# A change to a kernel

A Trainium2 kernel in raw Bass. Each change is traced through the code before it is run; then its result is given, and at the end why.

## The inputs

From the reference program:

~~~python
kernel_name = 'mk_gnn_resnorm_d2_gnn_r8_50df99'
~~~

The reference program's inputs, by name, type and shape:

~~~text
x: float32 [12500, 128]
src: int32 [200000]
dst: int32 [200000]
edge_attr_128: float32 [200000, 128]
edge_weight: float32 [200000]
L0_gnn_w: float32 [128, 128]
L0_gnn_b: float32 [128]
L1_gnn_u: float32 [1, 128]
L1_gnn_W1: float32 [256, 256]
L1_gnn_b1: float32 [256]
L1_gnn_W2: float32 [128, 256]
L1_gnn_b2: float32 [128]
~~~

## The kernel

This version passes the check below. Parts that the changes do not touch are left out, as marked.

~~~python
from collections import namedtuple
from contextlib import ExitStack
from math import ceil, floor, sqrt
import numpy as np
import concourse.bass as bass
from concourse import mybir
F32 = mybir.dt.float32
BF16 = mybir.dt.bfloat16
F16 = mybir.dt.float16
I32 = mybir.dt.int32
ALU = mybir.AluOpType
ACT = mybir.ActivationFunctionType
AX = mybir.AxisListType
P = 128
SLOTS = 4
GROUP = P * SLOTS
EPS = 1e-5
HEAD = 123
EARLY = 8
# ... lines 20 to 31 stand in the diff
TILE_NODES = 22.5
A_HALF = REACH + OVERHANG
NEAR = 32
# ... lines 35 to 38 left out
CHECKED_SLOT = 18
LAST_TILES = 10
# ... lines 41 to 47 stand in the diff
def wait_apart(engine, semaphore, count, waited):
    engine.wait_ge(semaphore, count)
    if not isinstance(count, int):
        engine.sem_inc(waited, 1)
def build(nc, x, src, src_tail, dst, dst_tail, weight, weight_tail, attr, w0, b0, w1, b1, w2, b2, out):
    N, D = x.shape
    E = attr.shape[0]
    HID = b1.shape[0] * b1.shape[1]
    HALVES = HID // P
    assert D == P and HALVES == 2
    FULL = E // GROUP
    TAIL = (E - FULL * GROUP) // SLOTS
    NG = FULL + 1
# ... lines 61 to 65 left out
    NS = NG - HEAD
    TILES = HEAD * SLOTS
    assert TILES <= 512
    BLOCKS = -(-N // P)
    LAST_ROWS = N - (BLOCKS - 1) * P
    UNITS = -(-BLOCKS // UNIT)
# ... lines 72 to 82 left out
    def most(g):
        return min(N - 1, ceil(middle(g) + sqrt(spread_2(g)) + 1))
# ... lines 85 to 88 left out
    BOUND = SPAN * ceil((most(HEAD) + CHUNK) / SPAN)
# ... lines 90 to 92 left out
        at = u * SPAN
# ... lines 94 to 116 left out
        return sum(1 for i in range(NS) if least(HEAD + i) < end)
    def attr_needed(end):
        return sum(1 for a in range(HEAD) if least(a) < end)
# ... lines 120 to 132 left out
        return sum(X_LOAD for slot in x_part_at if slot <= i - 2) // 2
    LAST_SLOT = NS - LAST_TILES
    def beside(capacity):
        products, tiles_of, seq, half_of, done, slots = [], [], [], {}, [], {}
        filling, at, since = [None, None], {}, {}
        low, high, c, h, left, lane_left = 0, CHUNKS - 1, None, 0, 0.0, 0.0
        for i in range(NS):
            first = len(seq)
# ... lines 141 to 180 left out
    products_in, tiles_in, tile_seq, half_of, chunk_seq, chunk_slot = beside(hi)
# ... lines 182 to 196 left out
    for k in range(1, LAPS + 1):
        edge = BOUND + k * RS
        if edge < N:
            merge_slot[max(i for i in range(NS) if least(HEAD + i) < edge) + 2] = k
    assert all(i <= NS for i in merge_slot)
    def complete(u):
        end = min(N, (u + 1) * SPAN)
        at = [sparse_needed(end)]
# ... lines 205 to 227 stand in the diff
        count += 1
        sparse_count.append(count)
        if attr_of(i - 1) is not None:
            count += 1
            attr_count.append(count)
# ... lines 233 to 238 left out
    def counts_for(u):
        end = min(N, (u + 1) * SPAN)
        need = [0]
        if sparse_needed(end):
            need.append(sparse_count[sparse_needed(end) - 1])
        if u * SPAN < BOUND:
            need.append(attr_count[attr_needed(end) - 1])
            need += [chunk_count[c] for c in chunks_needed(u)]
        need += [n for k, n in merge_count.items() if BOUND + k * RS < end]
        return max(need)
# ... lines 249 to 259 left out
    with ctx:
        def sbuf(name, shape, dtype=F32):
            return ctx.enter_context(nc.sbuf_tensor(name, shape, dtype))
        def psum(name):
            return ctx.enter_context(nc.psum_tensor(name, [P, 512], F32))
        def sem(name):
            return ctx.enter_context(nc.semaphore(name))
# ... lines 267 to 287 left out
        ident = sbuf("ident", [P, P])
# ... lines 289 to 292 left out
        w0_sb = sbuf("w0_sb", [P, D])
        w1_sb = sbuf("w1_sb", [P, 2, HID])
        b1_sb = sbuf("b1_sb", [P, HALVES])
        w2_sb = sbuf("w2_sb", [P, HALVES, D])
# ... lines 297 to 305 stand in the diff
        tables = sbuf("tables", [P, max(TILES, NS)], I32)
# ... lines 307 to 324 left out
        spot = temp("spot", [P, 10])
        row0 = temp("row0", [P, P])
        bias = temp("bias", [P, 2, D])
# ... lines 328 to 330 left out
        dst_t = temp("dst_t", [P, NG, SLOTS])
        base_t = temp("base_t", [P, NG, SLOTS])
# ... lines 333 to 341 left out
        ones = temp("ones", [P, P])
        lap = temp("lap", [P, 2, NG])
        drift = temp("drift", [P, 6, NG])
        base_lap = temp("base_lap", [P, NS])
        widest = temp("widest", [P, 64])
# ... lines 347 to 352 left out
        A = big[:, BLOCKS * D:BLOCKS * D + 2 * BLOCKS * A_HALF].rearrange("p (k h a) -> p k h a", k=2, a=A_HALF)
# ... lines 354 to 356 left out
        wide_unit = scratch[:, SPAN:3 * SPAN].rearrange("p (k n) -> p k n", k=2)
# ... lines 358 to 363 left out
        near_ps = psum("near_ps")
# ... lines 365 to 372 stand in the diff
        first_dst_loaded = sem("first_dst_loaded")
# ... lines 374 to 407 left out
        attr_loaded = [sem(f"attr_loaded{i}") for i in range(ATTR_RING)]
# ... lines 409 to 434 left out
        x1T_copied = sem("x1T_copied")
        h_ready = sem("h_ready")
# ... lines 437 to 443 stand in the diff
        wide_step = sem("wide_step")
# ... lines 445 to 454 left out
        FIRST_COLS = slice(HEAD_COLS, HEAD_COLS + EARLY * SLOTS)
        X_LOADS = X_PARTS + 1
# ... lines 457 to 463 stand in the diff
        weights = plane_w[:, :].rearrange("p (g s) -> p g s", s=SLOTS)
# ... lines 465 to 470 left out
        def attr_loads(i):
            if i < EARLY:
                return 1
# ... lines 474 to 502 stand in the diff
        def loaded(engine, table, at, n, most_of):
            return nc.values_load_multi_w_load_instructions(
                table[0:1, at:at + n], engines=[engine.engine], min_val=0, max_val=most_of,
                skip_runtime_bounds_check_because="the tables are clamped where they are made")[1]
        def shifts_of(engine):
# ... lines 508 to 516 left out
        def _(sp):
# ... lines 518 to 522 left out
            def load_attr(i):
                to, semaphore = attr_sb[:, i % ATTR_RING, :, :], attr_loaded[i % ATTR_RING]
                if i < EARLY:
                    sp.dma_start(to.rearrange("p s d -> p (s d)"), attr_groups[HEAD + i]).then_inc(semaphore, 16)
                    return
                for c in range(SLOTS):
                    n = lines(i, c) // SLOTS
                    if HEAD + i < FULL:
                        sp.dma_start(to[:, c, :], by_tile[HEAD + i, c]).then_inc(semaphore, 16)
# ... lines 532 to 541 left out
            def load_x(k):
# ... lines 543 to 554 left out
                if k == X_PARTS - 1:
                    sp.dma_start(x_res[0:LAST_ROWS, BLOCKS - 1, :], x[(BLOCKS - 1) * P:N, :]).then_inc(x_loaded, 16)
            def store(u):
# ... lines 558 to 567 stand in the diff
                    a = attr_of(i)
                    if a is not None and a + HEAD_ATTR_RING < HEAD:
                        load_head_attr(a + HEAD_ATTR_RING)
                    j = i + ATTR_RING
                    if j < NS:
                        if HEAD + j == FULL:
                            sp.wait_ge(tail_zeroed, 2)
                        load_attr(j)
                    if i in x_part_at:
                        load_x(x_part_at[i])
                if i - 7 in unit_at:
# ... lines 579 to 585 stand in the diff
                    sp.dma_start(attr_sb[:, 0, :, :].rearrange("p s d -> p (s d)"),
# ... lines 587 to 597 left out
                with sp.Fori(0, UNITS - 1) as u:
                    sp.wait_ge(s_ready[0], UNITS + u)
                    sp.dma_start(wide_x, x[bass.ds(u * SPAN, SPAN), :].rearrange("(c p) d -> p c d", p=P)
                                 ).then_inc(wide_x_loaded, 16)
                    store(wide_unit_of(u))
                last = (UNITS - 1) * SPAN
                sp.wait_ge(s_ready[0], 2 * UNITS - 1)
# ... lines 605 to 612 stand in the diff
            pool.iota(spot_i[:, 0:1], pattern=[[1, 1]], base=0, channel_multiplier=1).then_inc(consts_ready, 1)
            def gather(i):
                wait(pool, near_ready, i - ROWS_RING + 1)
# ... lines 616 to 623 left out
            for i in range(EARLY):
                gather(i)
            pool.wait_ge(src_ready, SLOTS)
            for i in range(EARLY, NS):
# ... lines 628 to 634 stand in the diff
                                                bass.IndirectOffsetOnAxis(ap=wide_src[0:n, s:s + 1], axis=0)
# ... lines 636 to 639 left out
                pool.wait_ge(wide_loaded, 64 * NG)
                wide_gather(TAIL)
        @block.vector
        def _(dve):
            steps = [0]
            def step(instruction):
                steps[0] += 1
                instruction.then_inc(setup_step, 1)
                dve.wait_ge(setup_step, steps[0])
# ... lines 649 to 654 left out
            V.memset(bias[:, :, :], 0.0).then_inc(rows_zeroed, 1)
# ... lines 656 to 672 left out
            V.tensor_scalar(four[:, :], iota[:, 0:NEAR], spot[:, 1:2], None, ALU.is_equal).then_inc(spots_ready, 1)
            def make_onehot(i):
                wait(dve, near_ready, i - 1)
# ... lines 676 to 683 left out
            def make_place(i):
                wait(dve, group_ready, i - 1)
# ... lines 686 to 688 left out
            V.tensor_copy(dst_t[:, HEAD:HEAD + EARLY, :], first_dst_i[:, :, :]).then_inc(first_ready, 1)
            dve.wait_ge(first_ready, 1)
# ... lines 691 to 698 stand in the diff
            V.tensor_copy(ramp[:, :], iota_i[:, 0:COUNT])
# ... lines 700 to 736 left out
            def find_head_locals():
# ... lines 738 to 743 left out
                step(V.tensor_tensor(local_t[:, :, :], dst_t[:, 0:HEAD, :], base_t[:, 0:HEAD, :], ALU.subtract))
                step(V.tensor_copy(attr_base_i[:, :], lap[32:33, 0, 0:HEAD]))
            def find_laps():
                V.tensor_scalar(base_lap[:, 0:NS - EARLY], base_t[:, HEAD + EARLY:NG, 0], spot[:, 6:7], None, ALU.is_ge
                                ).then_inc(laps_ready, 1)
# ... lines 749 to 755 stand in the diff
                dve.wait_ge(head_src_ready, SLOTS)
                step(V.tensor_copy(block_i[:, :, :], src_t[:, :, :]))
                step(V.tensor_single_scalar(block_i[:, :, :], block_i[:, :, :], 7, ALU.arith_shift_right))
                step(V.tensor_copy(block_t[:, :, :], block_i[:, :, :]))
                step(V.scalar_tensor_tensor(lane_t[:, :, :], block_t[:, :, :], float(-P), src_t[:, :, :], ALU.mult,
                                            ALU.add))
# ... lines 762 to 830 left out
            def check_windows():
# ... lines 832 to 835 left out
                step(V.tensor_tensor(over, f3, rest, ALU.mult))
                step(V.scalar_tensor_tensor(over, over, -94531.0, square, ALU.mult, ALU.add))
                step(too_wide(over, 100))
                n = kinds[0]
                step(V.tensor_tensor(widest[:, 0:n], widest[:, 0:n], limit[:, 0:n], ALU.is_gt))
# ... lines 841 to 847 stand in the diff
            def zero_tail():
                i = NS - 1
                at = lines(i, 2)
                for ring, buffer in ((ATTR_RING, attr_sb), (ROWS_RING, rows)):
                    V.memset(buffer[:, i % ring, 2:4, :], 0.0).then_inc(tail_zeroed, 1)
            def make_keys(k):
                t = tile_seq[k]
                g, s = t // SLOTS, t % SLOTS
                wait(dve, tile_ready, first_piece[max(0, k - TILE_RING + 1)])
# ... lines 857 to 862 left out
            def add_tile(k, at):
# ... lines 864 to 866 left out
                to = A[:, half_of[chunk_of[t]], :, bass.ds(at, 1)].rearrange("p h a -> p (h a)")
                dve.wait_ge(tile_copied, first_piece[k] + 1)
                wait(dve, tile_added, added_through[k] - 1)
                V.tensor_tensor(to, to, tile_ps[first_piece[k] % TILE_BANKS][:, 0:BLOCKS], ALU.add
                                ).then_inc(tile_added, 1)
            def add_group(i, base):
                w = window(HEAD + i)
                to = area[:, :, bass.ds(base, w)]
                dve.wait_ge(group_ready, i + 1)
                wait(dve, units_zeroed, zeroed_before(i))
                wait(dve, sums_added, sparse_count[i] - 1)
                V.tensor_tensor(to, to, group_ps[:, 0:2 * P].rearrange("p (k w) -> p k w", k=2)[:, :, 0:w],
                                ALU.add).then_inc(sums_added, 1)
            def add_head_attr(a, base):
                to = area[:, 1, bass.ds(base, NEAR)]
                dve.wait_ge(sums_added, attr_count[a] - 1)
                V.tensor_tensor(to, to, group_ps[:, 2 * P:2 * P + NEAR], ALU.add).then_inc(sums_added, 1)
            def make_chunk_place(c):
                wait(dve, chunk_placed, products_before[c])
                V.tensor_scalar(chunk_places[:, :], iota[:, 0:CHUNK], chunk_spot[:, c:c + 1], None, ALU.is_equal
                                ).then_inc(chunk_place_ready, 1)
            def add_chunk(c):
                base, = loaded(dve, chunk_base_i, c, 1, BOUND - CHUNK)
                to = area[:, 0, bass.ds(base, CHUNK)]
                dve.wait_ge(chunk_placed, products_before[c] + 1)
                dve.wait_ge(sums_added, chunk_count[c] - 1)
                V.tensor_tensor(to, to, group_ps[:, CHUNK_AT:CHUNK_AT + CHUNK], ALU.add).then_inc(sums_added, 1)
            def merge(k):
                n = merge_count[k]
                to, over = area[:, :, BOUND:BOUND + P], area[:, :, BOUND + RS:BOUND + RS + P]
                dve.wait_ge(sums_added, n - 2)
                V.tensor_tensor(to, to, over, ALU.add).then_inc(sums_added, 1)
                dve.wait_ge(sums_added, n - 1)
                V.memset(over, 0.0).then_inc(sums_added, 1)
            def blocks(ps, u):
                return ps[:, 0:u.nb * P].rearrange("p (c d) -> p c d", d=P)
            def find_moments(layer, u):
                dve.wait_ge(s_ready[layer], u.before + 1)
# ... lines 905 to 907 left out
                wait_apart(dve, stats_ready[layer], u.before + 1, dve_waited)
# ... lines 909 to 911 left out
            def normalise(layer, u, to, semaphore):
                dve.wait_ge(deviation_ready[layer], u.before + 1)
                V.reciprocal(deviation[:, layer, 1, 0:u.nb], deviation[:, layer, 0, 0:u.nb]
                             ).then_inc(inverse_ready[layer], 1)
                dve.wait_ge(inverse_ready[layer], u.before + 1)
# ... lines 917 to 920 left out
            def residual_0(u):
                wait(dve, x2_ready, u.through)
                dve.wait_ge(z_ready, u.before + 1)
                V.scalar_tensor_tensor(u.s1[:, 0:u.nb, :], blocks(u.ps[0], u), 0.0, u.x, ALU.max, ALU.add
                                       ).then_inc(s_ready[0], 1)
# ... lines 926 to 938 stand in the diff
            shift_for = shifts_of(dve)
            dve.wait_ge(area_zeroed, 1)
            for i in range(SLOTS_ALL):
                if i + 1 < NS:
# ... lines 943 to 950 stand in the diff
                if 0 <= j < NS:
                    if j % 4 == 0:
                        bases = loaded(dve, base_i, j, min(4, NS - j), BOUND + RS - 1)
                    add_group(j, bases[j % 4])
                    a = attr_of(j)
                    if a is not None:
# ... lines 957 to 997 left out
                    keep_wide()
# ... lines 999 to 1006 stand in the diff
                    residual_0(unit(unit_at[i - 1]))
                if i < NS:
                    for k in range(*tiles_in[i]):
                        while made < TILES and made < k + TILE_RING:
                            make_keys(made)
                            made += 1
# ... lines 1013 to 1019 stand in the diff
                dve.wait_ge(wide_zeroed, 1)
# ... lines 1021 to 1043 left out
                def dense(u, unit_u, loads):
                    dve.wait_ge(h_ready, 2 * UNITS + 2 * u)
                    V.tensor_copy(wide_unit[:, :, 0:unit_u.nb * P],
                                  wide_sums[:, :, bass.ds(unit_u.first, unit_u.nb * P)]).then_inc(wide_staged, 1)
# ... lines 1048 to 1056 left out
        def _(act):
            S = nc.scalar
            S.dma_start(first_dst_i[:, :, :].rearrange("p g s -> p (g s)"), dst[:, FIRST_COLS]
                        ).then_inc(first_dst_loaded, 16)
            S.dma_start(plane_i[:, 1, 0:MAIN], dst).then_inc(dst_loaded, 16)
            act.wait_ge(planes_zeroed, 1)
            S.dma_start(plane_i[0:TAIL, 1, MAIN:], dst_tail).then_inc(dst_loaded, 16)
# ... lines 1064 to 1068 left out
            S.dma_start(plane_w[:, 0:MAIN], weight).then_inc(weight_loaded, 16)
            S.dma_start(plane_w[0:TAIL, MAIN:], weight_tail).then_inc(weight_loaded, 16)
# ... lines 1071 to 1077 left out
            def copy_near(i):
                act.wait_ge(near_ready, i + 1)
                wait(act, group_ready, i - 1)
# ... lines 1081 to 1083 left out
            def copy_tile(k, at):
                t = tile_seq[k]
                c = chunk_of[t]
                for piece, (node, n) in enumerate(pieces(t)):
# ... lines 1088 to 1090 left out
                    if piece == 0:
                        wait(act, tile_copied, v)
                        if starts_chunk(t):
                            wait(act, chunk_ready, products_freeing[c])
                    product = tile_ps[v % TILE_BANKS][:, 0:n * BLOCKS].rearrange("p (a h) -> p h a", h=BLOCKS)
                    S.activation(A[:, half_of[c], :, bass.ds(at + (node + skip), n - skip)], product[:, :, skip:n],
                                 ACT.Copy).then_inc(tile_copied, 1)
            def deviate(layer, u):
                act.wait_ge(moments_ready[layer], u.before + 1)
                S.activation(deviation[:, layer, 0, 0:u.nb], moments[:, layer, 0:u.nb, 1], ACT.Sqrt, bias=eps[:, :]
                             ).then_inc(deviation_ready[layer], 1)
# ... lines 1102 to 1112 stand in the diff
                             ).then_inc(units_zeroed, 1)
            act.wait_ge(rows_zeroed, 1)
            for k in range(2):
                ins = S.activation(area[:, k, :], zero[:, 0:1].to_broadcast([P, AREA]), ACT.Copy)
# ... lines 1117 to 1119 left out
            for sb, dram in ((w0_sb[:, :], w0), (w1_sb[:, :, :], w1), (b1_sb[:, :], b1), (w2_sb[:, :, :], w2)):
                S.dma_start(sb, dram).then_inc(params_loaded, 16)
            for r in range(PARTS):
                at = slice(NEAR * r, NEAR * r + 1)
                S.dma_start(bias[at, 0, :], b0.rearrange("d o -> o d")).then_inc(params_loaded, 16)
                S.dma_start(bias[at, 1, :], b2).then_inc(params_loaded, 16)
# ... lines 1126 to 1153 left out
            def copy_chunk(c):
                act.wait_ge(chunk_ready, products_before[c] + 1)
                wait(act, chunk_placed, products_before[c])
                S.activation(chunk_staged[:, :], chunk_ps[:, 0:D], ACT.Copy).then_inc(chunk_copied, 1)
            shift_for = shifts_of(act)
            for i in range(SLOTS_ALL):
# ... lines 1160 to 1185 left out
                    zero_half(0)
                if i + 1 in chunk_in:
# ... lines 1188 to 1198 stand in the diff
                            act.wait_ge(shifts_ready, 1)
                        if k in first_of_half:
                            act.wait_ge(A_zeroed, first_of_half[k])
# ... lines 1202 to 1216 stand in the diff
                dense(wide_unit_of(UNITS - 1, 2))
        @block.tensor
        def _(pe):
            T = nc.tensor
# ... lines 1221 to 1227 stand in the diff
                for c in range(SLOTS):
                    ins = T.matmul(base_ps[c][:, 0:NG], row0[:, :], dst_t[:, :, c], start=True, stop=True)
# ... lines 1230 to 1241 stand in the diff
                pe.wait_ge(near_copied, i + 1)
# ... lines 1243 to 1245 left out
                T.matmul(group_ps[:, P:P + w], staged[:, b, 0, :], places[:, b, 0:w], start=True, stop=True)
# ... lines 1247 to 1256 left out
            def near(i):
                b = i % 2
                pe.wait_ge(onehot_ready, i + 1)
                wait(pe, near_copied, i)
                pe.wait_ge(attr_loaded[i % ATTR_RING], attr_count_of(i))
# ... lines 1262 to 1277 left out
            def tile(k):
                pe.wait_ge(keys_ready, k + 1)
                for piece, (node, n) in enumerate(pieces(tile_seq[k])):
                    v = first_piece[k] + piece
                    if v >= TILE_BANKS:
                        pe.wait_ge(tile_copied, v - TILE_BANKS + 1)
                        wait(pe, tile_added, added_through[place_of_piece[v - TILE_BANKS]])
# ... lines 1285 to 1289 left out
            def contract(c, lo, hi):
                if lo == 0 and hi > 0:
                    pe.wait_ge(tile_copied, first_piece[last_place[c] + 1])
                    pe.wait_ge(tile_added, added_through[last_place[c]])
                    wait(pe, chunk_copied, products_before[c])
# ... lines 1295 to 1302 left out
            def z(u):
                wait(pe, sums_added, u.need)
                wait(pe, s_ready[1], u.through)
                for c in range(u.nb):
                    to = u.ps[0][:, c * P:(c + 1) * P]
# ... lines 1308 to 1315 stand in the diff
            def x1_transposed(u):
                pe.wait_ge(x1_ready, u.before + 1)
                wait(pe, hT_ready, HALVES * u.through)
# ... lines 1319 to 1337 stand in the diff
                                       stop=(k == HALVES - 1))
                ins.then_inc(y_ready, 1)
            for i in range(SLOTS_ALL):
# ... lines 1341 to 1353 left out
                if i < NS:
                    (c, lo, hi), (first, end) = products_in[i], tiles_in[i]
                    shares = max(1, end - first)
                    for k in range(shares):
                        contract(c, lo + (hi - lo) * k // shares, lo + (hi - lo) * (k + 1) // shares)
                        if first + k < end:
                            tile(first + k)
                if i in unit_at:
# ... lines 1362 to 1374 stand in the diff
                    with pe.Fori(0, WINDOWS) as v:
# ... lines 1376 to 1386 left out
                def dense(u, unit_u):
# ... lines 1388 to 1394 stand in the diff
                dense(UNITS - 1, wide_unit_of(UNITS - 1, 2))
# ... lines 1396 to 1406 left out
    hid, both = L1_gnn_W1.shape
# ... lines 1408 to 1425 left out
~~~

## The check

Each version is built for the chip and then run in the instruction-level simulator with its race detector on. The run must end, and the outputs must be finite and agree with the reference within bounds. A version can fail by a data race, a semaphore race, a deadlock, NaN or inf, wrong values, a read of memory that it has not written, or a refusal by the build. The simulator fills memory that was never written with NaN and refuses most reads of bytes that still belong to an earlier tile.

## Change 1, to the kernel above

~~~diff
--- before.py
+++ after.py
@@ -20,12 +20,12 @@
 LAG = 10
 UNIT = 3
 SPAN = UNIT * P
-RS = 3 * SPAN
+RS = 4 * SPAN
 ROWS_RING = 5
 ATTR_RING = 4
 HEAD_ATTR_RING = 2
 TILE_RING = 3
-TILE_BANKS = 3
+TILE_BANKS = 4
 CHUNK = 64
 REACH = 63
 OVERHANG = 9
@@ -41,7 +41,7 @@
 X_LOAD = 7
 X_EARLY = 5
 X_SLOTS = (9, 20)
-Unit = namedtuple("Unit", "before through stored need first nb sums0 sums1 x s1 x1 x1T hT x2 ps")
+Unit = namedtuple("Unit", "before through stored store need first nb sums0 sums1 x s1 x1 x1T hT x2 ps")
 def wait(engine, semaphore, count):
     if not isinstance(count, int) or count > 0:
         engine.wait_ge(semaphore, count)
@@ -205,23 +205,33 @@
         if u * SPAN < BOUND:
             at += [attr_needed(end) + LAG] + [chunk_slot[c] for c in chunks_needed(u)]
         return max(at + [i for i, k in merge_slot.items() if BOUND + k * RS < end]) + 1
-    order = sorted(range(UNITS), key=lambda u: (complete(u), u))
-    z_slot, set_of = {}, {}
-    at, open_from = 0, [0, max(chunk_slot.values()) + 1]
-    for u in order[:-1]:
-        k = min(range(2), key=lambda k: max(open_from[k], complete(u), at + 1))
-        z_slot[u] = at = max(open_from[k], complete(u), at + 1)
-        set_of[u], open_from[k] = k, at + 5
-    assert order[-1] == UNITS - 1
-    z_slot[UNITS - 1], set_of[UNITS - 1] = at + 2, 2
-    used_through = {u: max((k + 1 for k, v in enumerate(order[:order.index(u)]) if set_of[v] == set_of[u] % 2), default=0)
+    def latest(u):
+        return min((i - 5 for i in range(NS) if most(HEAD + i) + P > u * SPAN + RS), default=None
+                   ) if u * SPAN >= BOUND else None
+    last_for = {u: latest(u) for u in range(UNITS)}
+    order, z_slot, set_of = [], {}, {}
+    i, open_from = 0, [0, max(chunk_slot.values()) + 1]
+    while len(order) < UNITS - 1:
+        k = min(range(2), key=lambda k: open_from[k])
+        ready = [u for u in range(UNITS - 1) if u not in z_slot and complete(u) <= i]
+        soon = [u for u in range(UNITS) if u not in z_slot and last_for[u] is not None and complete(u) < i + 6]
+        pick = [u for u in ready if last_for[u] is not None] or [
+            u for u in ready if all(last_for[w] >= i + 6 for w in soon)]
+        if open_from[k] <= i and pick:
+            u = min(pick, key=lambda u: (last_for[u] or NS, complete(u)))
+            order.append(u)
+            z_slot[u], set_of[u], open_from[k] = i, k, i + 6
+        i += 1
+    z_slot[UNITS - 1], set_of[UNITS - 1] = max(i + 1, complete(UNITS - 1)), 2
+    order.append(UNITS - 1)
+    used_through = {u: max((k + 1 for k, v in enumerate(order[:order.index(u)]) if set_of[v] == set_of[u]), default=0)
                     for u in order}
     SLOTS_ALL = max(z_slot.values()) + 8
     unit_at = {i: u for u, i in z_slot.items()}
     zeroed = [u for u in range(UNITS) if u * SPAN >= BOUND and u * SPAN + RS < N]
     def zeroed_before(i):
         n = sum(1 for u in zeroed if most(HEAD + i) + P > u * SPAN + RS)
-        assert all(z_slot[u] + 4 < i + 1 for u in zeroed[:n])
+        assert all(z_slot[u] + 5 < i + 1 for u in zeroed[:n])
         return n
     count, sparse_count, attr_count, chunk_count, merge_count = 0, [], [], {}, {}
     for i in range(1, NS + 1):
@@ -297,9 +307,7 @@
         bias_parts = sbuf("bias_parts", [P, 2, D], BF16)
         s1 = sbuf("s1", [P, UNIT, D])
         x1 = sbuf("x1", [P, UNIT, D])
-        x1T = sbuf("x1T", [P, SPAN])
         hT = sbuf("hT", [P, HALVES, SPAN])
-        x2 = sbuf("x2", [P, UNIT, D])
         stats = sbuf("stats", [P, 2, UNIT, 6])
         moments = sbuf("moments", [P, 2, UNIT, 2])
         deviation = sbuf("deviation", [P, 2, 2, UNIT])
@@ -365,8 +373,9 @@
         group_ps = psum("group_ps")
         tile_ps = [psum(f"tile_ps{i}") for i in range(TILE_BANKS)]
         chunk_ps = psum("chunk_ps")
-        dense_ps = [psum("dense_ps0"), psum("dense_ps1")]
-        base_ps = [*tile_ps, chunk_ps]
+        dense_ps = psum("dense_ps")
+        base_ps = tile_ps
+        assert TILE_BANKS == SLOTS
         CHUNK_AT = 2 * P + NEAR
         consts_ready = sem("consts_ready")
         first_src_loaded = sem("first_src_loaded")
@@ -437,7 +446,7 @@
         hT_ready = sem("hT_ready")
         y_ready = sem("y_ready")
         x2_ready = sem("x2_ready")
-        x2_stored = sem("x2_stored")
+        x2_stored = [sem(f"x2_stored{i}") for i in range(3)]
         wide_zeroed = sem("wide_zeroed")
         wide_loaded = sem("wide_loaded")
         wide_gathered = sem("wide_gathered")
@@ -457,7 +466,8 @@
         def x_loads_for(blocks):
             k = -(-blocks // X_LOAD)
             return k + 1 if k == X_PARTS else k
-        STORES = 16 * (UNITS + 1)
+        STORES = [16 * sum(1 for u in order if set_of[u] == k) for k in range(3)]
+        STORES[2] += 16
         by_tile = attr[0:FULL * GROUP, :].rearrange("(g c t s) d -> g c s t d", c=SLOTS, t=NEAR, s=SLOTS)
         tail_by_tile = attr[FULL * GROUP:E, :].rearrange("(t s) d -> s t d", s=SLOTS)
         planes = plane_i[:, :, :].rearrange("p k (g s) -> p k g s", s=SLOTS)
@@ -474,29 +484,35 @@
             return SLOTS if HEAD + i < FULL else SLOTS * sum(1 for c in range(SLOTS) if lines(i, c))
         def attr_count_of(i):
             return 16 * sum(attr_loads(j) for j in range(i % ATTR_RING, i + 1, ATTR_RING))
-        buffers = (s1, x1, x1T, hT, x2, dense_ps)
+        buffers = (s1, x1, s1[:, :, :].rearrange("p c d -> p (c d)"), hT, x1, [dense_ps] * 5)
         free = big[:, BLOCKS * D:BLOCKS * D + 6 * SPAN]
         late_buffers = (*(free[:, SPAN * k:SPAN * (k + 1)].rearrange("p (c d) -> p c d", d=D) for k in range(2)),
                         free[:, 2 * SPAN:3 * SPAN],
                         free[:, 3 * SPAN:5 * SPAN].rearrange("p (k n) -> p k n", k=HALVES),
-                        free[:, 5 * SPAN:6 * SPAN].rearrange("p (c d) -> p c d", d=D), [*tile_ps, chunk_ps])
+                        free[:, 5 * SPAN:6 * SPAN].rearrange("p (c d) -> p c d", d=D), [*tile_ps, tile_ps[0]])
         last_buffers = (attr_sb[:, 0, 0:2, :], attr_sb[:, 0, 2:4, :], attr_sb[:, 1, :, :].rearrange("p c d -> p (c d)"),
                         attr_sb[:, 2, :, :].rearrange("p (k c) d -> p k (c d)", k=HALVES), attr_sb[:, 3, :, :],
-                        [near_ps, group_ps, *dense_ps])
-        assert ATTR_RING == 4 and TILE_BANKS == 3
+                        [near_ps, group_ps, chunk_ps, near_ps, group_ps])
+        assert ATTR_RING == 4 and TILE_BANKS == 4
         def unit(u):
             nb = min(UNIT, BLOCKS - u * UNIT)
             at = home(u)
             before = order.index(u)
             through = used_through[u]
-            return Unit(before, through, 16 * before if through else 0, counts_for(u), u * SPAN, nb,
+            stored = 16 * sum(1 for v in order[:before] if set_of[v] == set_of[u])
+            return Unit(before, through, stored, x2_stored[set_of[u]], counts_for(u), u * SPAN, nb,
                         area[:, 0, at:at + nb * P], area[:, 1, at:at + nb * P], x_res[:, u * UNIT:u * UNIT + nb, :],
                         *(buffers, late_buffers, last_buffers)[set_of[u]])
         def wide_unit_of(u, nb=UNIT):
-            return Unit(UNITS + u, UNITS + u, STORES + 16 * u, 0, u * SPAN, nb, wide_unit[:, 0, 0:nb * P],
+            return Unit(UNITS + u, UNITS + u, STORES[0] + 16 * u, x2_stored[0], 0, u * SPAN, nb, wide_unit[:, 0, 0:nb * P],
                         wide_unit[:, 1, 0:nb * P], wide_x[:, 0:nb, :], *buffers)
         def hidden_bank(u, k):
-            return u.ps[len(u.ps) - HALVES + k][:, 0:u.nb * P]
+            return u.ps[2 + k][:, 0:u.nb * P]
+        def apart(u, k):
+            return all(u.ps[2 + k] is not bank for bank in u.ps[:2])
+        def wait_for_stores(engine):
+            for k in range(3):
+                engine.wait_ge(x2_stored[k], STORES[k])
         def of_wide(engine):
             engine.wait_ge(wide_known, 1)
             return engine.value_load(wide_i[0:1, 0:1], min_val=0, max_val=1)
@@ -558,10 +574,10 @@
                 sp.wait_ge(x2_ready, u.before + 1)
                 if u.nb == UNIT:
                     sp.dma_start(out[bass.ds(u.first, SPAN), :].rearrange("(c p) d -> p c d", p=P), u.x2[:, :, :]
-                                 ).then_inc(x2_stored, 16)
+                                 ).then_inc(u.store, 16)
                     return
-                sp.dma_start(out[u.first:u.first + P, :], u.x2[:, 0, :]).then_inc(x2_stored, 16)
-                sp.dma_start(out[u.first + P:N, :], u.x2[0:LAST_ROWS, 1, :]).then_inc(x2_stored, 16)
+                sp.dma_start(out[u.first:u.first + P, :], u.x2[:, 0, :]).then_inc(u.store, 16)
+                sp.dma_start(out[u.first + P:N, :], u.x2[0:LAST_ROWS, 1, :]).then_inc(u.store, 16)
             for i in range(SLOTS_ALL):
                 if i < NS:
                     sp.wait_ge(near_ready, i + 1)
@@ -579,7 +595,7 @@
                     store(unit(unit_at[i - 7]))
             wide = of_wide(sp)
             with sp.If(wide > 0):
-                sp.wait_ge(x2_stored, STORES)
+                wait_for_stores(sp)
                 sp.sem_inc(wide_summed, 1)
                 with sp.Fori(0, FULL) as g:
                     sp.wait_ge(wide_summed, 1 + g * WINDOWS)
@@ -605,8 +621,8 @@
                 sp.dma_start(wide_x[:, 0, :], x[last:last + P, :]).then_inc(wide_x_loaded, 16)
                 sp.dma_start(wide_x[0:LAST_ROWS, 1, :], x[last + P:N, :]).then_inc(wide_x_loaded, 16)
                 store(wide_unit_of(UNITS - 1, 2))
-                sp.wait_ge(x2_stored, 2 * STORES)
-            sp.wait_ge(x2_stored, STORES)
+                sp.wait_ge(x2_stored[0], STORES[0] + 16 * (UNITS + 1))
+            wait_for_stores(sp)
         @block.gpsimd
         def _(pool):
             pool.iota(iota_i[:, :], pattern=[[1, max(COUNT, 512)]], base=0, channel_multiplier=0).then_inc(consts_ready, 1)
@@ -628,7 +644,7 @@
                 gather(i)
             wide = of_wide(pool)
             with pool.If(wide > 0):
-                pool.wait_ge(x2_stored, STORES)
+                wait_for_stores(pool)
                 def wide_gather(n):
                     for s in range(SLOTS):
                         pool.indirect_dma_start(rows[0:n, 0, s, :], None, x,
@@ -691,8 +707,8 @@
             V.tensor_copy(place_s[:, 0:EARLY], spot[:, 1:2].to_broadcast([P, EARLY]))
             dve.wait_ge(first_spread, 1)
             V.tensor_tensor(local_s[:, 0:EARLY, :], dst_t[:, HEAD:HEAD + EARLY, :],
-                            dense_ps[0][:, 0:EARLY].unsqueeze(2).to_broadcast([P, EARLY, SLOTS]), ALU.subtract)
-            step(V.tensor_scalar(lap[0:1, 0, 0:EARLY], dense_ps[0][0:1, 0:EARLY], 0.0, float(BOUND + RS - 1), ALU.max,
+                            dense_ps[:, 0:EARLY].unsqueeze(2).to_broadcast([P, EARLY, SLOTS]), ALU.subtract)
+            step(V.tensor_scalar(lap[0:1, 0, 0:EARLY], dense_ps[0:1, 0:EARLY], 0.0, float(BOUND + RS - 1), ALU.max,
                                  ALU.min))
             make_onehot(0)
             V.tensor_copy(base_i[:, 0:EARLY], lap[0:1, 0, 0:EARLY]).then_inc(first_bases, 1)
@@ -749,7 +765,7 @@
             def make_bases():
                 dve.wait_ge(laps_summed, 1)
                 at = lap[0:1, 1, 0:NS - EARLY]
-                step(V.tensor_tensor(at, dense_ps[1][0:1, 0:NS - EARLY], base_t[0:1, HEAD + EARLY:NG, 0], ALU.add))
+                step(V.tensor_tensor(at, chunk_ps[0:1, 0:NS - EARLY], base_t[0:1, HEAD + EARLY:NG, 0], ALU.add))
                 step(V.tensor_scalar(at, at, 0.0, float(BOUND + RS - 1), ALU.max, ALU.min))
                 step(V.tensor_copy(base_i[:, EARLY:NS], at))
             def make_tables():
@@ -841,7 +857,7 @@
                 V.tensor_reduce(widest[:, 63:64], widest[:, 0:n], axis=AX.X, op=ALU.max).then_inc(widest_ready, 1)
             def keep_wide():
                 dve.wait_ge(widest_summed, 1)
-                step(V.tensor_scalar(widest[0:1, 62:63], dense_ps[0][0:1, 0:1], 0.5, None, ALU.is_ge))
+                step(V.tensor_scalar(widest[0:1, 62:63], dense_ps[0:1, 0:1], 0.5, None, ALU.is_ge))
                 V.tensor_copy(wide_i[0:1, :], widest[0:1, 62:63]).then_inc(wide_known, 1)
                 dve.wait_ge(wide_known, 1)
                 V.memset(x_res[:, BLOCKS - 1, :], 0.0).then_inc(temps_done, 1)
@@ -926,13 +942,13 @@
                 find_moments(0, u)
             def residual_1(u):
                 dve.wait_ge(y_ready, u.before + 1)
-                V.tensor_tensor(u.s1[:, 0:u.nb, :], blocks(u.ps[0], u), u.x1[:, 0:u.nb, :], ALU.add
+                V.tensor_tensor(u.s1[:, 0:u.nb, :], blocks(u.ps[4], u), u.x1[:, 0:u.nb, :], ALU.add
                                 ).then_inc(s_ready[1], 1)
                 find_moments(1, u)
             def norm_0(u):
+                wait(dve, u.store, u.stored)
                 normalise(0, u, u.x1, x1_ready)
             def norm_1(u):
-                wait(dve, x2_stored, u.stored)
                 normalise(1, u, u.x2, x2_ready)
             made = 0
             bases = attr_bases = None
@@ -943,8 +959,8 @@
                     make_onehot(i + 1)
                 if i < NS:
                     make_place(i)
-                if i - 6 in unit_at:
-                    norm_1(unit(unit_at[i - 6]))
+                if i - 7 in unit_at:
+                    norm_1(unit(unit_at[i - 7]))
                 if i - 2 in unit_at:
                     norm_0(unit(unit_at[i - 2]))
                 j = i - 1
@@ -999,8 +1015,8 @@
                 if i == NS - 1 - max(ROWS_RING, ATTR_RING) + 1:
                     dve.wait_ge(near_ready, NS - min(ROWS_RING, ATTR_RING))
                     zero_tail()
-                if i - 5 in unit_at:
-                    residual_1(unit(unit_at[i - 5]))
+                if i - 6 in unit_at:
+                    residual_1(unit(unit_at[i - 6]))
                 if i - 1 in unit_at:
                     if unit_at[i - 1] == order[0]:
                         dve.wait_ge(x_loaded, 16 * X_LOADS)
@@ -1013,7 +1029,7 @@
                         add_tile(k, shift_for(tile_seq[k]))
             wide = of_wide(dve)
             with dve.If(wide > 0):
-                dve.wait_ge(x2_stored, STORES)
+                wait_for_stores(dve)
                 V.memset(big[:, 0:2 * SUMS], 0.0)
                 V.tensor_copy(wide_iota[:, :], ramp[:, 0:WIDE]).then_inc(wide_zeroed, 1)
                 dve.sem_inc(wide_added, 1)
@@ -1102,11 +1118,10 @@
             def copy_x1T(u):
                 act.wait_ge(x1T_ready, u.before + 1)
                 S.activation(u.x1T[:, 0:u.nb * P], u.ps[1][:, 0:u.nb * P], ACT.Copy).then_inc(x1T_copied, 1)
-            def relu(u):
-                for k in range(HALVES):
-                    act.wait_ge(h_ready, HALVES * u.before + k + 1)
-                    S.activation(u.hT[:, k, 0:u.nb * P], hidden_bank(u, k), ACT.Relu, bias=b1_sb[:, k:k + 1]
-                                 ).then_inc(hT_ready, 1)
+            def relu(u, k):
+                act.wait_ge(h_ready, HALVES * u.before + k + 1)
+                S.activation(u.hT[:, k, 0:u.nb * P], hidden_bank(u, k), ACT.Relu, bias=b1_sb[:, k:k + 1]
+                             ).then_inc(hT_ready, 1)
             def zero_unit(u):
                 at = home(u)
                 S.activation(area[:, :, at:at + SPAN], zero[:, 0:1].unsqueeze(2).to_broadcast([P, 2, SPAN]), ACT.Copy
@@ -1188,11 +1203,13 @@
                     copy_chunk(chunk_in[i + 1])
                 if i - 3 in unit_at:
                     copy_x1T(unit(unit_at[i - 3]))
-                if i - 4 in unit_at:
-                    u = unit_at[i - 4]
-                    relu(unit(u))
+                if i - 5 in unit_at:
+                    u = unit_at[i - 5]
+                    relu(unit(u), 1)
                     if u in zeroed:
                         zero_unit(u)
+                if i - 4 in unit_at:
+                    relu(unit(unit_at[i - 4]), 0)
                 if i < NS:
                     for k in range(*tiles_in[i]):
                         if k == 0:
@@ -1202,15 +1219,16 @@
                         copy_tile(k, shift_for(tile_seq[k]))
                 if i - 1 in unit_at:
                     deviate(0, unit(unit_at[i - 1]))
-                if i - 5 in unit_at:
-                    deviate(1, unit(unit_at[i - 5]))
+                if i - 6 in unit_at:
+                    deviate(1, unit(unit_at[i - 6]))
             wide = of_wide(act)
             with act.If(wide > 0):
-                act.wait_ge(x2_stored, STORES)
+                wait_for_stores(act)
                 def dense(u):
                     deviate(0, u)
                     copy_x1T(u)
-                    relu(u)
+                    relu(u, 0)
+                    relu(u, 1)
                     deviate(1, u)
                 with act.Fori(0, UNITS - 1) as u:
                     dense(wide_unit_of(u))
@@ -1221,7 +1239,7 @@
             def spread_first():
                 pe.wait_ge(first_ready, 1)
                 pe.wait_ge(spots_ready, 1)
-                T.matmul(dense_ps[0][:, 0:EARLY], row0[:, :], dst_t[:, HEAD:HEAD + EARLY, 0], start=True, stop=True
+                T.matmul(dense_ps[:, 0:EARLY], row0[:, :], dst_t[:, HEAD:HEAD + EARLY, 0], start=True, stop=True
                          ).then_inc(first_spread, 1)
             def spread_bases():
                 pe.wait_ge(dst_turned, 2)
@@ -1230,12 +1248,12 @@
                 ins.then_inc(base_spread, 1)
             def sum_laps():
                 pe.wait_ge(laps_ready, 1)
-                T.matmul(dense_ps[1][0:1, 0:NS - EARLY], spot[:, 7:8], base_lap[:, 0:NS - EARLY], start=True, stop=True
+                T.matmul(chunk_ps[0:1, 0:NS - EARLY], spot[:, 7:8], base_lap[:, 0:NS - EARLY], start=True, stop=True
                          ).then_inc(laps_summed, 1)
             spread_first()
             def sum_widest():
                 pe.wait_ge(widest_ready, 1)
-                T.matmul(dense_ps[0][:, 0:1], ones[:, :], widest[:, 63:64], start=True, stop=True
+                T.matmul(dense_ps[:, 0:1], ones[:, :], widest[:, 63:64], start=True, stop=True
                          ).then_inc(widest_summed, 1)
             def place(i):
                 w, b = window(HEAD + i), i % 2
@@ -1308,8 +1326,8 @@
                     T.matmul(to, unit_rows[:, :], bias_parts[:, 0, :], start=True, stop=False)
                     ins = T.matmul(to, u.sums0[:, c * P:(c + 1) * P], w0_sb[:, :], start=False, stop=True)
                 ins.then_inc(z_ready, 1)
-                if len(u.ps) == 4:
-                    for k in range(HALVES):
+                for k in range(HALVES):
+                    if apart(u, k):
                         hidden_from_sums(u, k)
             def hidden_from_sums(u, k):
                 T.matmul(hidden_bank(u, k), w1_sb[:, 1, k * P:(k + 1) * P], u.sums1, start=True, stop=False)
@@ -1319,19 +1337,18 @@
                 for c in range(u.nb):
                     ins = T.transpose(u.ps[1][:, c * P:(c + 1) * P], u.x1[:, c, :], ident[:, :])
                 ins.then_inc(x1T_ready, 1)
-            def hidden(u):
-                for k in range(HALVES):
-                    if len(u.ps) == 2:
-                        if k == 1:
-                            pe.wait_ge(x1T_copied, u.before + 1)
-                        hidden_from_sums(u, k)
-                    pe.wait_ge(x1T_copied, u.before + 1)
-                    T.matmul(hidden_bank(u, k), w1_sb[:, 0, k * P:(k + 1) * P], u.x1T[:, 0:u.nb * P], start=False, stop=True
-                             ).then_inc(h_ready, 1)
+            def hidden(u, k):
+                pe.wait_ge(x1T_copied, u.before + 1)
+                if not apart(u, k):
+                    if u.ps[2] is u.ps[3] and k == 1:
+                        pe.wait_ge(hT_ready, HALVES * u.before + 1)
+                    hidden_from_sums(u, k)
+                T.matmul(hidden_bank(u, k), w1_sb[:, 0, k * P:(k + 1) * P], u.x1T[:, 0:u.nb * P], start=False, stop=True
+                         ).then_inc(h_ready, 1)
             def y(u):
                 pe.wait_ge(hT_ready, HALVES * u.before + HALVES)
                 for c in range(u.nb):
-                    to = u.ps[0][:, c * P:(c + 1) * P]
+                    to = u.ps[4][:, c * P:(c + 1) * P]
                     T.matmul(to, unit_rows[:, :], bias_parts[:, 1, :], start=True, stop=False)
                     for k in range(HALVES):
                         ins = T.matmul(to, u.hT[:, k, c * P:(c + 1) * P], w2_sb[:, k, :], start=False,
@@ -1362,13 +1379,14 @@
                     z(unit(unit_at[i]))
                 if i - 2 in unit_at:
                     x1_transposed(unit(unit_at[i - 2]))
-                if i - 3 in unit_at:
-                    hidden(unit(unit_at[i - 3]))
-                if i - 4 in unit_at:
-                    y(unit(unit_at[i - 4]))
+                for k in reversed(range(HALVES)):
+                    if i - 3 - k in unit_at:
+                        hidden(unit(unit_at[i - 3 - k]), k)
+                if i - 5 in unit_at:
+                    y(unit(unit_at[i - 5]))
             wide = of_wide(pe)
             with pe.If(wide > 0):
-                pe.wait_ge(x2_stored, STORES)
+                wait_for_stores(pe)
                 def wide_group(g, n):
                     pe.wait_ge(wide_loaded, 64 * g + 64)
                     wait_apart(pe, wide_gathered, 64 * g + 64, pe_waited)
@@ -1388,7 +1406,8 @@
                     pe.wait_ge(wide_staged, u + 1)
                     z(unit_u)
                     x1_transposed(unit_u)
-                    hidden(unit_u)
+                    hidden(unit_u, 0)
+                    hidden(unit_u, 1)
                     y(unit_u)
                 with pe.Fori(0, UNITS - 1) as u:
                     dense(u, wide_unit_of(u))
~~~

### Trace

1. Hunks in order.
   - `RS` goes 3→4 `SPAN` (1536) and `TILE_BANKS` 3→4.
   - `Unit` gains `store`.
   - A new scheduler makes `order`, `z_slot` and `set_of`. Sets reopen after 6 slots, and `used_through` counts the same set only.
   - The `zeroed_before` assert uses `+ 5`.
   - SBUF `x1T` and `x2` go.
   - `dense_ps` becomes one bank, and `base_ps = tile_ps`.
   - `x2_stored` becomes three semaphores, and `STORES` a list.
   - Set 0: x1T is a view of `s1`, x2 is `x1`, and PSUM is `[dense_ps] * 5`. Set 1 has four tile banks. The last set is near, group, chunk, near, group.
   - Stores and end waits use the new semaphores.
   - Setup products move: `sum_laps` to `chunk_ps`, `sum_widest` to `dense_ps`.
   - DVE: `residual_1` at i-6, `norm_1` at i-7, and the store wait moves into `norm_0`.
   - ACT: `relu` is split, half 0 at i-4 and half 1 at i-5. `deviate(1)` is at i-6.
   - PE: `hidden` is split into i-3 and i-4, `y` at i-5 writes `ps[4]`.

2. Space. PSUM: near, group, four tile, chunk and dense make 8 banks of 2 KiB, exactly the 8 there are. SBUF: if `area` holds RS columns twice, it grows 384·2·4 = 3072 B per partition. The removed `x1T` (1536 B) and `x2` (3·128·4 = 1536 B) give back 3072 B. The net is zero. Semaphores grow by two; no limit is near in the printed lines.

3. Do the counts keep unit order on PE? Take A with z at slot 10 and B at 11. PE slot 13 does hidden(A,0). Slot 14 runs `reversed(range(HALVES))`: k=1 gives 14-4=10, hidden(A,1), then k=0 gives 11, hidden(B,0). `h_ready` therefore climbs A0, A1, B0, B1, matching `HALVES * u.before + k + 1`. ACT slot 14 does relu(A,0), slot 15 does relu(A,1) and then relu(B,0). `hT_ready` is in the same order.

4. Does hidden(A,1) hang on `pe.wait_ge(hT_ready, HALVES * u.before + 1)`? PE slot 14 waits on ACT slot 14's relu(A,0). Ahead of that on ACT are copy_x1T(B), which needs PE slot 13, and a relu half 1 of a unit with z=9, which needs PE slot 13. ACT's tile copies for slot 14 come after the relu, and PE's tiles of slot 14 come before hidden, so neither closes a cycle. y(A) in PE slot 15 needs relu(A,1) in ACT slot 15, which needs PE slot 14. ACT lines 1160-1185 are left out; from the printed ones no cycle appears.

5. One bank for everything in set 0. z writes `dense_ps` and residual_0 reads it. The transpose waits `x1_ready`, which follows that read. hidden(0) waits `x1T_copied` before `hidden_from_sums` overwrites. hidden(1) waits for relu(0). y waits `HALVES * u.before + HALVES`, both relus. The next z in the set waits `s_ready[1]` at `u.through`, so y was read. Each start/stop group closes before the next start in the bank; only hidden's start and its closing matmul form a pair, and on PE they stand together. The Trainium skill's rule that a start clears the whole bank's bits is therefore not met by an open group.

6. SBUF aliasing in set 0. copy_x1T writes `s1`. norm_0's read of `s1` ended before `x1_ready`, then `x1T_ready`, then the copy. residual_1 writes `s1` after `y_ready`, and y waited on relus of both hidden products, the readers of x1T. norm_1 writes `x1` as x2. residual_1's read of it ended at `s_ready[1]`, which find_moments waits for, and the transposes ended before `x1T_ready`. The next unit writes `x1` in norm_0, and `wait(dve, u.store, u.stored)` now stands there, so moving it out of norm_1 was necessary and is done. The next residual_0 writes `s1` after `x2_ready` at `through`.

7. Reuse distance. Set 0 has z at s and s+6. z at PE s+6 needs residual_1 at DVE s+6, which needs y at PE s+5. residual_0 at DVE s+7 needs norm_1, earlier in that same DVE slot. norm_0 at DVE s+8 needs the store that SP issues at s+7. SP's own wait there is `near_ready` and `x2_ready`, both reached. No cycle.

8. Shared `stats` and `deviation` with adjacent units: norm_1(A) at s+7 precedes residual_1(B) at s+7 in DVE's slot. ACT's deviate(1,B) waits for moments made after it. The distance between norm and residual is one slot, so the buffers turn over safely. Layer 0 is untouched.

9. Store semaphores. A completion count is safe only when no other DMA in flight can fill it. Within set 0 or set 1 the next store follows norm_0's wait for all prior ones, so one is in flight. Set 2 has two DMAs and is only waited for at 32, the full total. The wide branch adds UNITS-1+2 = UNITS+1 stores to `x2_stored[0]`, matching `STORES[0] + 16 * (UNITS + 1)`. `wide_unit_of` waits `STORES[0] + 16 * u`, also consistent.

10. Set 1 opens at `max(chunk_slot.values()) + 1`. Are the tile banks free, given that `u.need` may be smaller than the chunk counts? The last contract waited `tile_added` and `tile_copied` on PE itself, so PE has already seen every reader of those banks finish. The late buffers lie over `A`; residual_0 writes them after `z_ready`, behind PE's last reads. `ps[2]` and `ps[3]` are apart from t0 and t1, so their open groups meet no other start. y in t0 follows residual_0's read.

11. Last unit, `through` = 0. It writes near_ps, and group_ps and chunk_ps also serve it. Its need covers the last sparse add, hence the group read and the near copy before it. Hidden half 0 starts in chunk_ps during z; the chunk copies fed sums already counted. Half 1 is in near_ps, not apart, so it starts after `x1T_copied`, hence after residual_0. y in group_ps comes after the x1T copy. No other unit uses its buffers in `attr_sb` or its banks near, group and chunk, so dropping `% 2` is justified.

12. Setup banks. base_ps[3] is now tile_ps[3], and v=3 no longer waits for a tile copy. The keys derive from tables that need the base values, so `keys_ready` follows the reads; the copies are in left-out lines. `sum_laps` in chunk_ps is read by make_bases, and the first contract waits for `tile_added` from the later DVE stream. `sum_widest` shares dense_ps with z as dense_ps[0] did. keep_wide must precede the last of the x loads that residual_0 of `order[0]` waits for. The first z cannot be before the smallest `complete`, so it is not earlier than the old one.

13. The ring. `zero_unit` follows relu(u,1), and so the last reader of sums1 on PE, at ACT slot s+5. `latest` gives s ≤ i-5, the same bound. Does zeroing follow the prefix order that `zeroed_before` counts? The pick minimises `last_for`, which rises with u, so it does. Whether every deadline is met depends on constants left out; units with deadlines are preferred, and others are held back when one is near within 6 slots. The merge lap follows RS, and bases are clamped to `BOUND + RS - 1`. The lap constants in `spot` are left out.

14. SLOTS_ALL = last z + 8 covers the i-7 trips of norm_1 and store. For the wide branch, `relu(u, 0)` and `relu(u, 1)` match PE's hidden 0 and 1.

15. Weighing. No fault was found. The riskiest new access is norm_0's write into `x1` while the previous unit's store may still read it, closed by `wait(dve, u.store, u.stored)`. Next is the reuse of dense_ps by half 1, closed by the `hT_ready` wait. What remains is the deadline assert in the build and unseen lines. The forecast is a pass.

Verdict before the run: it passes the check (chance of passing: 80 in 100).

### Result

The version passed the check. It also gave the right result on a Trainium2 chip.

## Why change 1 passed

A near version failed with a data race:

~~~text
PsumBankConflict: PSUM bank conflict (core 0): PE WRITE(dense_ps) and the earlier Activation READ(dense_ps) both use PSUM bank 7, partitions 0-31, and nothing orders them: the earlier instruction is Activation instruction #2336 and engine PE is only synchronized with Activation instructions through #2335.
Prior Instruction I-30101 : ACT Activation wait:S[h_ready]>=56 out=[dt.float32@hT_set+384:[[768, 128], [1, 384]]] in=[dt.float32@dense_ps_set:[[512, 128], [1, 384]], dt.float32@b1_sb_set+1:[[2, 128], [1, 1]], 1, 0] func=ActivationFunctionType.Relu  update:S[hT_ready]++1
[cut]
~~~

From that version to this one (the hunks that bear on the fault; 20 others are left out):

~~~diff
--- before.py
+++ after.py
@@ -1201,6 +1204,4 @@
                 if i - 3 in unit_at:
                     copy_x1T(unit(unit_at[i - 3]))
-                if i - 4 in unit_at:
-                    relu(unit(unit_at[i - 4]), 0)
                 if i - 5 in unit_at:
                     u = unit_at[i - 5]
@@ -1208,4 +1209,6 @@
                     if u in zeroed:
                         zero_unit(u)
+                if i - 4 in unit_at:
+                    relu(unit(unit_at[i - 4]), 0)
                 if i < NS:
                     for k in range(*tiles_in[i]):
@@ -1377,5 +1380,5 @@
                 if i - 2 in unit_at:
                     x1_transposed(unit(unit_at[i - 2]))
-                for k in range(HALVES):
+                for k in reversed(range(HALVES)):
                     if i - 3 - k in unit_at:
                         hidden(unit(unit_at[i - 3 - k]), k)
~~~

Two units can be one slot apart, and `h_ready` and `hT_ready` each count every half of every unit, so both engines must work in unit order. With z at 10 and 11, PE slot 14 holds both `hidden(A,1)` and `hidden(B,0)`. `for k in reversed(range(HALVES))` takes A's half 1 first. In ACT slot 15, `relu(unit(u), 1)` for A now stands before `relu(unit(unit_at[i - 4]), 0)` for B. Both counters therefore rise A0, A1, B0, B1.

The near version had `for k in range(HALVES)` on PE and the half 0 relu first on ACT, giving A0, B0, A1, B1. Its message fits this: `wait:S[h_ready]>=56` with `b1_sb_set+1` is `relu` half 1 of the unit with `before` 27 (2·27+2). That unit's `y` waits for `hT_ready` 56, which relu(B,0) supplied. PE was thus synchronized only through Activation #2335, and nothing ordered its write after the read of `dense_ps` by #2336. The message does not name the PE write; it is likely the bias matmul of that `y`.

The deciding rule, that a threshold names an instruction only if increments come in counted order, follows from the code and the message. The Trainium skill's PSUM page adds that two engines on one bank and quadrant at the same time collide.

The trace in hindsight. Step 3 decided it: it ran PE slot 14 and ACT slot 15 and found both counts in unit order. Step 5 then used that count for `y`.

Step 5 is false in "only hidden's start and its closing matmul form a pair". `z` also opens with a bias matmul (`stop=False`) and closes with a second, and `y` uses three matmuls per block. Each group closes before the next start in `dense_ps`, so its conclusion stands.

Step 13's prefix order is incomplete: a rising `last_for` orders only units already ready, so completion order matters too. It leaned on left-out constants, as steps 4, 10 and 12 did on unseen lines. The pass settles the deadline assert for these shapes. Whether the wide branch ran is not shown.

To carry over. When a stage is split into halves that share one counting semaphore, run two units one slot apart and check that the incrementing engine, and the engine that answers it, both work in the order the thresholds assume.
